# Gated cross-attention with a top-two mixture-of-experts feed-forward layer

A Trainium2 kernel in raw Bass, and a series of changes to it. Each change is traced through the code, then its result is given.

The kernel attends from eight token tiles of 128 rows to their contexts, then routes each token to two of sixteen experts. Each engine runs its own instruction stream, and named semaphores order the streams. The tensor engine walks `SLOTS` slots. In them it issues `scores_q` (for the row maxima), `scores_k` (transposed scores for the exponentials), `weigh_values`, small transposes and projections called jobs, and the expert matmuls `up` and `down`. The eight PSUM banks are reused by table: `emptied(j)` names the semaphore and count that say a job's bank has been read (for a `kv` job only its key rows), and `job` waits for it, and after a `kv` job for `v_ok` too, before the next job in that bank. Row maxima are split into two parts in `mt`, transposed by the `MT` jobs, and copied into rows `3 * QR:KR` of `q4`, so the `scores_k` matmul subtracts them.

## The inputs

The reference program's inputs, by name, type and shape:

~~~text
x: float32 [8, 128, 256]
ctx_2048: float32 [8, 128, 256]
mask_SxS2_bc0: bool [128, 128]
mask_BxS2_bk0: bool [8, 128]
g_xattn: float32 [1]
g_ffn: float32 [1]
L0_xattn_Wq: float32 [256, 256]
L0_xattn_bq: float32 [256]
L0_xattn_Wk: float32 [64, 256]
L0_xattn_bk: float32 [64]
L0_xattn_Wv: float32 [64, 256]
L0_xattn_bv: float32 [64]
L0_xattn_Wo: float32 [256, 256]
L0_xattn_bo: float32 [256]
L0_ffn_router_w: float32 [256, 16]
L0_ffn_gate_w: float32 [16, 256, 96]
L0_ffn_up_w: float32 [16, 256, 96]
L0_ffn_down_w: float32 [16, 96, 256]
~~~

## The kernel

This version passes the check below. Parts that the changes do not touch are left out, as marked.

~~~python
import numpy as np
from contextlib import ExitStack
import concourse.bass as bass
from concourse import mybir
P = 128
NB = 8
L = 128
NT = NB * L
D = 256
DC = D // P
HD = 8
G = 8
R = 4
GH = G // 2
QR = GH * HD
NQ = 2
TH = NT // NQ
TPH = NB // NQ
E = 16
F = 96
EPS = 1e-5
BIG = float(2 ** 100)
SCALE = 1.0 / float(np.sqrt(np.float32(HD)))
VW = 32
KR = 3 * QR + 2 * G
SQ_BANK = (0, 1, 5)
KZ = 3
LEAD = 12
RAMP = (8, 9, 11, 13, 15, 17, 19)
CH = NB * G
FT = E * F // P
UL = 3
WR = 4
CR = 3
GUC = 2 * DC * P
C_ID, C_G, C_IOTA, C_EPS, C_MH, C_E, C_N = 0, 128, 144, 160, 168, 176, 180
# ... lines 37 to 41 left out
ALU = mybir.AluOpType
ACT = mybir.ActivationFunctionType
X = mybir.AxisListType.X
def group_of(i):
    return 2 * (i % 4) + i // 4
# ... lines 47 to 59 left out
def expert_rows():
    e = np.arange(2 * E)[:, None] % E
    return (np.arange(FT * P)[None, :] // F == e).astype(np.bool_)
def build(nc, x, ctx_in, m_qk, m_pad, g_x, g_f, Wq, bq, Wk, bk, Wv, bv, Wo, bo, Rw, Gw, Uw, Dw, consts, pick, out):
    es = ExitStack()
    with es:
        def sb(name, shape, dt=F32):
            return es.enter_context(nc.sbuf_tensor(name, shape, dt))
        def sem(name):
            return es.enter_context(nc.semaphore(name))
# ... lines 70 to 79 left out
        NQW, NKW = DC * D, DC * P
# ... lines 81 to 88 left out
        NBC = 2 * R + 5
# ... lines 90 to 107 left out
        stats = sb("stats", [P, NB, 6])
        mv = sb("mv", [P, NB, 2])
        vare = sb("vare", [P, NB])
        rstd = sb("rstd", [P, NB])
        nmr = sb("nmr", [P, NB])
        mneg = sb("mneg", [P, R, G])
        mt = sb("mt", [P, R, KR], F32R)
        pT = sb("pT", [P, 2, G // 2, R * L])
        o_sb = sb("o_sb", [P, R * L])
        rden = sb("rden", [P, R, G])
        an = sb("an", [P, G, R, HD])
        aT = [sb(f"aT{i}", [P, DC, L], F32R) for i in range(2)]
        s16 = vT
# ... lines 121 to 143 left out
        def gu_view(t, flat):
            return t[:].rearrange(flat)[:, 0:WR * GUC].rearrange("p (s m c f) -> p s m c f", s=WR, m=2, c=DC)
# ... lines 146 to 149 left out
        comb_d = nc.dram_tensor("comb_d", (E, NT), F32).ap()
        bank = [es.enter_context(nc.psum_tensor(f"bank{i}", [P, 512], F32)) for i in range(8)]
# ... lines 152 to 163 left out
        rep_used = sem("rep_used")
        d_comb = [sem(f"d_comb{h}") for h in range(NQ)]
        var_ok = sem("var_ok")
        rstd_ok = sem("rstd_ok")
        xn_ok = sem("xn_ok")
        brow_ok = sem("brow_ok")
        d_qn = [sem(f"d_qn{r}") for r in range(R)]
        d_qc = [sem(f"d_qc{h}") for h in range(NQ)]
        d_kd = sem("d_kd")
        near_hi = sem("near_hi")
        far_hi = sem("far_hi")
        k_near = sem("k_near")
        q_near = sem("q_near")
        job_done = sem("job_done")
        job_hi = sem("job_hi")
# ... lines 179 to 204 left out
        PHASE_A = [("wkv",), ("c", 0, 0), ("c", 0, 1), ("wq",), ("x", 0, 0), ("x", 0, 1), ("bias",), ("kv", 0),
                   ("q", 0, 0), ("q", 0, 1), ("MT", 0)]
        AT_SLOT = {("vn", 0): 0, ("c", 1, 0): 0, ("c", 1, 1): 1, ("kv", 1): 3, ("x", 1, 0): 7, ("x", 1, 1): 8,
                   ("q", 1, 0): 9, ("q", 1, 1): 10, ("wo",): 12, ("vn", 1): 16}
        NORM_SLOT = {}
        for b in range(NB):
            if b:
                AT_SLOT["MT", b] = G * b - 3
            at = {0: (10, 13, 15, 18, 19), NB - 1: (9, 10, 12, 14, 15)}.get(b, (10, 12, 14, 18, 19))
            for j, k in zip((("TO", b), ("AT", b), ("WO", b), None, ("YT", b)), at):
                if j:
                    AT_SLOT[j] = G * b + k
                else:
                    NORM_SLOT[b] = G * b + k
        ROUTE = {"SC": (48, 73), "SN": (49, 75), "best": (51, 76), "weights": (53, 77), "CT": (55, 79)}
        for k in ("SC", "SN", "CT"):
            for h in range(NQ):
                AT_SLOT[k, h] = ROUTE[k][h]
        ORDER = [(t, h) for h in range(NQ) for t in range(WR)] + [(t, h) for t in range(WR, FT) for h in range(NQ)]
        LASTN = {t: max(n for n, (u, _) in enumerate(ORDER) if u == t) for t in range(FT)}
        UP_SLOT = {0: 64, 1: 66, 2: 70, 3: 74, 4: 77, 5: 80, 6: 81}
        WEIGH_SLOT = {0: 66, 1: 70, 2: 74, 3: 77, 4: 83}
        DOWN_SLOT = {0: 68, 1: 72, 2: 76, 3: 78}
        SLOTS = 84
        LATER = sorted(AT_SLOT, key=lambda j: AT_SLOT[j])
        JOBS = PHASE_A + LATER
        NA = len(PHASE_A)
# ... lines 232 to 237 left out
        ln = {j: n for n, j in enumerate(j for j in JOBS if j[0] not in ("MT", "q", "kv"))}
        def emptied(j):
            if j[0] == "MT":
                return mt_ok, j[1] + 1
            if j[0] == "q":
                return q_lo, DC * j[1] + j[2] + 1
            if j[0] == "kv":
                return k_ok, 2 * (j[1] + 1)
            return job_lo, ln[j] + 1
        A_BANK = (2, 3, 4, 5, 6, 7, 2, 4, 3, 6, 7, 7)
        BANK = {j: A_BANK[n] if n < NA else 6 + n % 2 for n, j in enumerate(JOBS)}
        def jbank(j):
            return bank[BANK[j]]
        def before(j):
            same = [k for k in JOBS[:jn[j]] if BANK[k] == BANK[j]]
            return same[-1] if same else None
        def issued(s):
            if s < 0:
                return G
            return RAMP[s] if s < len(RAMP) else min(CH, LEAD + s + 1)
        def ahead(s):
            return range(issued(s - 1), issued(s))
        def jobs_at(s):
            return [j for j in LATER if AT_SLOT.get(j) == s]
        def takes_at(s):
            return jobs_at(s - 1)
        def toks(t):
            return slice(t * L, (t + 1) * L)
        def half(h):
            return slice(h * TH, (h + 1) * TH)
        NEAR, FAR = slice(0, L), slice(L, TH)
        def pieces(t):
            out_, at = [], P * t
            while at < P * (t + 1):
                e = at // F
                n = min((e + 1) * F, P * (t + 1)) - at
                out_.append((e, at - e * F, at - e * F + n, at - P * t))
                at += n
            return out_
        block = es.enter_context(nc.Block())
        @block.sync
        def _(sp):
# ... lines 280 to 291 left out
            sp.dma_start(bperm[2 * R + 2:2 * R + 3, :].rearrange("a (u n) -> a u n", u=2),
                         bv.rearrange("(a n) -> a n", a=1).unsqueeze(1).to_broadcast([1, 2, 64])).then_inc(d_b, 16)
            sp.dma_start(gate[:, 0:1], g_x.rearrange("(a n) -> a n", a=1).to_broadcast([P, 1])).then_inc(d_gate, 16)
            sp.dma_start(gate[:, 1:2], g_f.rearrange("(a n) -> a n", a=1).to_broadcast([P, 1])).then_inc(d_gate, 16)
            sp.dma_start(bo_b[:], bo.rearrange("(a n) -> a n", a=1).to_broadcast([P, D])).then_inc(d_bo, 16)
            sp.dma_start(pad_u[:], m_pad.rearrange("(a b) k -> a (b k)", a=1).to_broadcast([P, NB * L])).then_inc(d_mask, 16)
            sp.dma_start(mqk_u[:], m_qk).then_inc(d_mask, 16)
            def copy_near(r):
                sp.wait_ge(near_hi, 2 + 2 * (r + 1))
                sp.dma_start(q4[2 * QR:3 * QR, :, r, NEAR].bitcast(F32), q4[0:QR, :, r, NEAR].bitcast(F32)).then_inc(d_qn[r], 16)
            def spread_queries(h):
                at = FAR if h == 0 else slice(0, TH)
                to = slice(h * TH + at.start, h * TH + at.stop)
                if h == 0:
                    sp.wait_ge(far_hi, 2 + DC)
                else:
                    sp.wait_ge(job_hi, hn["q", 1, DC - 1] + 1)
                for k, qc in ((0, qc_hi[h]), (2, qc_hi[h]), (1, qc_lo[:])):
                    if k == 1:
                        sp.wait_ge(*emptied(("q", h, DC - 1)))
                    for i in range(4):
                        sp.dma_start(q4[k * QR:(k + 1) * QR, i % 2, i // 2::2, to].bitcast(F32),
                                     qc[i * QR:(i + 1) * QR, :, at].bitcast(F32)).then_inc(d_qc[h], 16)
# ... lines 315 to 317 left out
            sp.dma_start(c_sb[:, TPH:NB, :], ctx_in[TPH:NB].rearrange("b p d -> p b d")).then_inc(d_ctx, 16)
            sp.dma_start(wo_n[:], Wo.rearrange("(o p) d -> p o d", p=P)).then_inc(d_wo, 16)
            sp.dma_start(rw_n[:], Rw.rearrange("(c p) e -> p c e", p=P)).then_inc(d_rw, 16)
            for r in range(R):
                copy_near(r)
            sp.wait_ge(far_hi, 2)
            sp.dma_start(k4[QR:2 * QR, :, FAR].bitcast(F32), k4[0:QR, :, FAR].bitcast(F32)).then_inc(d_kd, 16)
            spread_queries(0)
            sp.wait_ge(job_hi, hn["kv", 1] + 2)
            sp.dma_start(k4[QR:2 * QR, :, TH:NT].bitcast(F32), k4[0:QR, :, TH:NT].bitcast(F32)).then_inc(d_kd, 16)
            spread_queries(1)
            sp.wait_ge(job_done, jn["c", 1, 1] + 1)
            sp.wait_ge(mask_ok, 2)
            def load_tile(t):
                if t >= WR:
                    sp.wait_ge(wd_ok, t - WR + 1)
                s = t % WR
                for m, W in enumerate((Gw, Uw)):
                    for e, f0, f1, at in pieces(t):
                        sp.dma_start(raw_gu[:, s, m, :, at:at + f1 - f0],
                                     W[e, :, f0:f1].rearrange("(c p) f -> p c f", p=P)).then_inc(d_raw[s], 16)
                sp.dma_start(raw_d[:, s], Dw.rearrange("e f d -> (e f) d")[t * P:(t + 1) * P]).then_inc(d_raw[s], 16)
            def repeat_weights(n):
                t, h = ORDER[n]
                if t == 0:
                    sp.wait_ge(*emptied(("CT", h)))
                    sp.dma_start(comb_d[:, half(h)], comb_t[:, half(h)]).then_inc(d_comb[h], 16)
                    sp.wait_ge(d_comb[h], 16)
                if n >= CR:
                    sp.wait_ge(rep_used, n - CR + 1)
                for e, f0, f1, at in pieces(t):
                    sp.dma_start(c_rep[at:at + f1 - f0, n % CR],
                                 comb_d[e:e + 1, half(h)].to_broadcast([f1 - f0, TH])).then_inc(d_rep[n % CR], 16)
            for t in range(2 * WR):
                load_tile(t)
# ... lines 353 to 367 left out
        def _(pool):
            n_own = [0]
            def step(ins):
                n_own[0] += 1
                ins.then_inc(pool_step, 1)
                pool.wait_ge(pool_step, n_own[0])
            def inverse_deviation(k, t0, n):
                pool.wait_ge(var_ok, k + 1)
                step(pool.tensor_tensor(vare[:, t0:t0 + n], mv[:, t0:t0 + n, 1], cst[:, C_EPS:C_EPS + n], ALU.add))
                power = pool.tensor_tensor(rstd[:, t0:t0 + n], vare[:, t0:t0 + n], cst[:, C_MH:C_MH + n], ALU.pow)
                if k:
                    step(power)
                    step(pool.tensor_tensor(nmr[:, t0:t0 + n], mv[:, t0:t0 + n, 0], rstd[:, t0:t0 + n], ALU.mult))
                    pool.tensor_scalar(nmr[:, t0:t0 + n], nmr[:, t0:t0 + n], -1.0, None, ALU.mult).then_inc(rstd_ok, 1)
                else:
                    power.then_inc(rstd_ok, 1)
# ... lines 384 to 391 left out
            pool.memset(mt[:].bitcast(F32), 0.0)
            pool.tensor_copy(ident_b[:], ident).then_inc(pool_init, 1)
            def separate_keys(b):
                if b >= KZ:
                    pool.wait_ge(st_done, G * (b - KZ + 1))
                s = b % KZ
                for hf in range(2):
                    if b < 2:
                        pool.wait_ge(k_near if b == 0 else k_ok, hf + 1)
                    if b in (1, TPH):
                        pool.wait_ge(d_kd, 16 * (1 + b // TPH))
                    g = slice(GH * hf, GH * (hf + 1))
                    ins = pool.tensor_tensor(
                        kz[0:KR, s, g],
                        k4[0:KR, hf, toks(b)].bitcast(F32).unsqueeze(1).to_broadcast([KR, GH, L]),
                        cst[0:KR, C_G + GH * hf:C_G + GH * (hf + 1)].unsqueeze(2).to_broadcast([KR, GH, L]), ALU.mult)
                    ins.then_inc(kz_ok, 1)
            pool.wait_ge(masks_f, 2)
# ... lines 410 to 412 left out
            pool.tensor_tensor(cmask[:, 1:NB], padf[:, L:NB * L].rearrange("p (b k) -> p b k", b=NB - 1),
                               mqk[:].unsqueeze(1).to_broadcast([P, NB - 1, L]), ALU.add).then_inc(mask_ok, 1)
            separate_keys(1)
            separate_keys(2)
# ... lines 417 to 420 left out
            def add_bias(b):
                pool.tensor_tensor(xb_sb[:, b], x_sb[:, b], bo_b[:], ALU.add).then_inc(xb_ok, 1)
            add_bias(0)
            add_bias(1)
            def split_weights(t):
                s = t % WR
                pool.wait_ge(d_raw[s], raw_count[t])
                if t == 0:
                    pool.wait_ge(job_done, jn["kv", 1] + 1)
                    pool.wait_ge(d_qc[1], 16 * 3 * 4)
                gu = raw_gu[:, s]
                if t >= WR:
                    pool.wait_ge(u_done, LASTN[t - WR] + 1)
                step(pool.tensor_tensor(w_gu[0][:, s], gu, zero[:].unsqueeze(2).unsqueeze(3).to_broadcast([P, 2, DC, P]), ALU.add))
                pool.tensor_tensor(w_gu[1][:, s], gu, w_gu[0][:, s].bitcast(F32), ALU.subtract).then_inc(w_ok, 1)
                if t >= WR:
                    pool.wait_ge(y_done, 2 * (LASTN[t - WR] + 1))
                step(pool.tensor_tensor(w_d[0][:, s], raw_d[:, s], zero[:].to_broadcast([P, D]), ALU.add))
                pool.tensor_tensor(w_d[1][:, s], raw_d[:, s], w_d[0][:, s].bitcast(F32), ALU.subtract).then_inc(wd_ok, 1)
            for b in range(NB):
                if b + KZ < NB:
                    if b + KZ == TPH:
                        pool.wait_ge(*emptied(("kv", 1)))
                    separate_keys(b + KZ)
                if b == 1:
                    pool.memset(rw[0][:].bitcast(F32), 0.0)
                    pool.memset(rw[1][:].bitcast(F32), 0.0).then_inc(pool_init, 1)
                if b + 2 < NB:
                    add_bias(b + 2)
                if b in (2, 3, 4, 5):
                    split_weights(b - 2)
                inverse_deviation(NQ + b, b, 1)
                if b in (TPH, NB - 1):
                    h = b // (NB - 1)
                    t4 = slice(h * TPH, (h + 1) * TPH)
                    pool.wait_ge(dif_ok, h + 1)
                    pool.tensor_tensor(e2[:, t4], cst[:, C_E:C_E + TPH], dif[:, t4], ALU.pow).then_inc(e2_ok, 1)
            for t in range(WR, FT):
                split_weights(t)
        @block.scalar
        def _(sc):
            sc.dma_start(cst[:], consts).then_inc(d_cst, 16)
            sc.dma_start(wkv_n[0:64, :], Wk).then_inc(d_wkv, 16)
            sc.dma_start(wkv_n[64:128, :], Wv).then_inc(d_wkv, 16)
            def high(j):
# ... lines 466 to 481 left out
                        if hf == 0:
                            ins.then_inc(job_hi, 1)
                elif k == "q":
                    ins = nc.scalar.activation(qc_hi[1][:, j[2]], ps[:], ACT.Identity,
                                               bias=bias[:, 2 * R + 3 + j[2]:2 * R + 4 + j[2]])
                elif k == "MT":
                    rows = slice(3 * QR, KR)
                    src = ps[rows, :].rearrange("p (r q) -> p r q", r=R)
                    nc.scalar.copy(q4[rows, 0, :, toks(j[1])], src)
                    nc.scalar.copy(q4[rows, 1, :, toks(j[1])], src).then_inc(mt_ok, 1)
                    return
                elif k == "AT":
                    if j[1]:
                        sc.wait_ge(job_done, jn["WO", j[1] - 1] + 1)
                    ins = nc.scalar.copy(aT[0][:], ps[:, 0:D].rearrange("p (c q) -> p c q", c=DC))
                elif k == "YT":
                    ins = nc.scalar.copy(xT[0][:, :, toks(j[1])], ps[:, 0:D].rearrange("p (c q) -> p c q", c=DC))
                ins.then_inc(job_hi, 1)
            def keys_high(at, done):
                for hf in range(2):
                    nc.scalar.activation(k4[0:QR, hf, at], jbank(("kv", 0))[QR * hf:QR * (hf + 1), at],
                                         ACT.Identity, bias=bias[QR * hf:QR * (hf + 1), 2 * R + hf:2 * R + hf + 1]).then_inc(done, 1)
            def queries_near_high(c):
                sc.wait_ge(job_done, jn["q", 0, c] + 1)
                for i in range(4):
                    hf, r, src = i % 2, 2 * c + i // 2, QR * i
                    nc.scalar.activation(q4[0:QR, hf, r, NEAR], jbank(("q", 0, c))[src:src + QR, NEAR], ACT.Identity,
                                         bias=bias[src:src + QR, hf * R + r:hf * R + r + 1]).then_inc(near_hi, 1)
            def take_values(h):
                nc.scalar.activation(vT[64:128, half(h)], jbank(("kv", h))[64:128, :], ACT.Identity,
                                     bias=bias[64:128, 2 * R + 2:2 * R + 3]).then_inc(v_ok, 1)
            for j in PHASE_A:
                if j == ("kv", 0):
                    sc.wait_ge(d_gate, 32)
                    nc.scalar.activation(tg[:], gate[:], ACT.Tanh).then_inc(tg_ok, 1)
                    sc.wait_ge(*emptied(("bias",)))
                    sc.wait_ge(pool_init, 1)
                    sc.wait_ge(job_done, jn[j] + 1)
# ... lines 520 to 525 left out
                    for c in range(DC):
                        sc.wait_ge(q_near, 2 * (c + 1))
                        nc.scalar.activation(qc_hi[0][:, c, FAR], jbank(("q", 0, c))[:, FAR], ACT.Identity,
                                             bias=bias[:, 2 * R + 3 + c:2 * R + 4 + c]).then_inc(far_hi, 1)
                if j in hn:
                    high(j)
            high(("MT", 0))
            def copy_o(b):
                sc.wait_ge(pv_done, 2 * b + 2)
                if b:
                    sc.wait_ge(job_done, jn["TO", b - 1] + 1)
                nc.scalar.copy(o_sb[:], bank[4][:]).then_inc(o_ok, 1)
            def normalise(k, t):
                sc.wait_ge(rstd_ok, k + 1)
                nc.scalar.activation(xn[:, t], x_sb[:, t], ACT.Identity, bias=nmr[:, t:t + 1], scale=rstd[:, t:t + 1]).then_inc(xn_ok, 1)
            def silu(n):
                sc.wait_ge(g_done, n + 1)
                if n >= 2:
                    sc.wait_ge(u_free, n - 1)
                nc.scalar.activation(act_g[:, n % 2], bank[0][:], ACT.Silu).then_inc(a_ok, 1)
            for s in range(SLOTS):
                for j in takes_at(s):
# ... lines 548 to 574 left out
        def _(ve):
            n_own = [0]
            def own(ins):
                n_own[0] += 1
                return ins.then_inc(vec, 1)
            def settle():
                ve.wait_ge(vec, n_own[0])
            def statistics(t0, n):
                for t in range(t0, t0 + n):
                    own(nc.vector.bn_stats(stats[:, t], x_sb[:, t]))
                settle()
                for t in range(t0, t0 + n):
                    ins = nc.vector.bn_aggr(mv[:, t], stats[:, t])
                ins.then_inc(var_ok, 1)
            def normalise(k, t0, n):
                ve.wait_ge(rstd_ok, k + 1)
                for t in range(t0, t0 + n):
                    ins = nc.vector.tensor_scalar(xn[:, t], x_sb[:, t], mv[:, t, 0:1], rstd[:, t:t + 1],
                                                  ALU.subtract, ALU.mult)
                ins.then_inc(xn_ok, 1)
            def minus(dst, ps, hi):
                return nc.vector.tensor_tensor(dst, ps, hi.bitcast(F32), ALU.subtract)
            def minus_biased(dst, ps, col, hi):
                return nc.vector.scalar_tensor_tensor(dst, ps, col, hi.bitcast(F32), ALU.add, ALU.subtract)
            def keys_low(at, hi, n, done):
                for hf in range(2):
                    ve.wait_ge(hi, n + hf + 1)
                    if at == NEAR:
                        nc.vector.tensor_copy(k4[QR:2 * QR, hf, at], k4[0:QR, hf, at].bitcast(F32))
                    minus_biased(k4[2 * QR:3 * QR, hf, at], jbank(("kv", 0))[QR * hf:QR * (hf + 1), at],
                                 bias[0:QR, 2 * R + hf:2 * R + hf + 1], k4[0:QR, hf, at]).then_inc(done, 1)
            def queries_near_low(c, parts):
                for i in parts:
                    ve.wait_ge(near_hi, 2 + 4 * c + i + 1)
                    hf, r, src = i % 2, 2 * c + i // 2, QR * i
                    ins = minus_biased(q4[QR:2 * QR, hf, r, NEAR], jbank(("q", 0, c))[src:src + QR, NEAR],
                                       bias[0:QR, hf * R + r:hf * R + r + 1], q4[0:QR, hf, r, NEAR])
                    if hf:
                        ins.then_inc(q_near, 1)
            def queries_low(h, c, at):
                minus_biased(qc_lo[:, c, at], jbank(("q", h, c))[:, at], bias[:, 2 * R + 3 + c:2 * R + 4 + c],
                             qc_hi[h][:, c, at]).then_inc(q_lo, 1)
            def take(j):
# ... lines 618 to 635 left out
                elif k == "kv":
                    s = half(j[1])
                    for hf in range(2):
                        ve.wait_ge(job_hi, hn[j] + hf + 1)
                        minus_biased(k4[2 * QR:3 * QR, hf, s], ps[QR * hf:QR * (hf + 1), :],
                                     bias[0:QR, 2 * R + hf:2 * R + hf + 1], k4[0:QR, hf, s]).then_inc(k_ok, 1)
                    return
                elif k == "vn":
# ... lines 644 to 653 left out
                elif k == "TO":
                    b = j[1]
                    v = ps[:].rearrange("p (r g c) -> p r g c", r=R, c=VW // 2)
                    if b:
                        ve.wait_ge(*emptied(("TO", b - 1)))
                        ve.wait_ge(job_done, jn["AT", b - 1] + 1)
                    own(nc.vector.reciprocal(rden[:], v[:, :, :, HD]))
# ... lines 661 to 680 left out
                if k == "WO":
                    ve.wait_ge(*emptied(j))
                    statistics(j[1], 1)
            ve.wait_ge(d_x0, 16)
# ... lines 685 to 698 left out
            nc.vector.tensor_copy(bperm[0:2 * R + 2, QR:P].rearrange("p (u n) -> p u n", n=QR),
                                  bperm[0:2 * R + 2, 0:QR].unsqueeze(1).to_broadcast([2 * R + 2, P // QR - 1, QR])).then_inc(brow_ok, 1)
            take(("x", 0, 0))
            take(("x", 0, 1))
# ... lines 703 to 709 left out
            def row_max(n):
                r, hf = n % G // 2, n % 2
                ve.wait_ge(s_done, n + 1)
                if n >= G:
                    ve.wait_ge(m_parts, n // G)
                nc.vector.tensor_reduce(mneg[:, r, 4 * hf:4 * hf + 4], bank[SQ_BANK[n % 3]][:].rearrange("p (g k) -> p g k", g=4),
                                        X, ALU.max, negate=True).then_inc(max_ok, 1)
            def max_parts(b):
                ve.wait_ge(max_ok, G * (b + 1))
                if b:
                    ve.wait_ge(job_done, jn["MT", b - 1] + 1)
                else:
                    ve.wait_ge(pool_init, 3)
                own(nc.vector.tensor_copy(mt[:, :, 3 * QR:3 * QR + G], mneg[:]))
                settle()
                nc.vector.tensor_tensor(mt[:, :, 3 * QR + G:KR], mneg[:], mt[:, :, 3 * QR:3 * QR + G].bitcast(F32), ALU.subtract).then_inc(m_parts, 1)
            def best_two(h):
                ve.wait_ge(*emptied(("SN", h)))
                tiles = range(h * TPH, (h + 1) * TPH)
                t4 = slice(h * TPH, (h + 1) * TPH)
                for t in tiles:
                    own(nc.vector.max(top[:, t], sn[:, t]))
                settle()
                nc.vector.tensor_tensor(dif[:, t4], top[:, t4, 1], top[:, t4, 0], ALU.subtract).then_inc(dif_ok, 1)
                for t in tiles:
                    own(nc.vector.max_index(topi[:, t], top[:, t], sn[:, t]))
                settle()
                own(nc.vector.tensor_copy(topf[:, t4, 0:2], topi[:, t4, 0:2]))
                settle()
                iota = cst[:, C_IOTA:C_IOTA + E].unsqueeze(1).to_broadcast([P, TPH, E])
                for i, cb in enumerate((cb1, cb2)):
                    own(nc.vector.tensor_tensor(cb[:, t4], iota, topf[:, t4, i].unsqueeze(2).to_broadcast([P, TPH, E]),
                                                ALU.is_equal))
            def expert_weights(h):
                t4 = slice(h * TPH, (h + 1) * TPH)
                ve.wait_ge(e2_ok, h + 1)
                own(nc.vector.tensor_scalar(den2[:, t4], e2[:, t4], 1.0, None, ALU.add))
                settle()
# ... lines 748 to 755 left out
                settle()
                nc.vector.tensor_tensor(comb[:, t4], cb1[:, t4], cb2[:, t4], ALU.add).then_inc(comb_ok, 1)
            def gated(n):
                ve.wait_ge(a_ok, n + 1)
                ve.wait_ge(u_done, n + 1)
                if n == 0:
                    ve.wait_ge(pv_done, 2 * NB)
                if n >= UL:
                    ve.wait_ge(rep_used, n - UL + 1)
                nc.vector.tensor_tensor(h_su[:, n % UL], act_g[:, n % 2], bank[1][:], ALU.mult).then_inc(u_free, 1)
            def weigh(n):
                ve.wait_ge(u_free, n + 1)
                ve.wait_ge(d_rep[n % CR], rep_count[n])
                if n:
                    ve.wait_ge(h_ok, n)
                nc.vector.tensor_tensor(h_all, h_su[:, n % UL], c_rep[:, n % CR], ALU.mult).then_inc(rep_used, 1)
                ve.wait_ge(rep_used, n + 1)
                if n >= 2:
                    ve.wait_ge(y_done, 2 * (n - 1))
                own(nc.vector.tensor_copy(hh[:, n % 2], h_all))
                settle()
                nc.vector.tensor_tensor(hl[:, n % 2], h_all, hh[:, n % 2].bitcast(F32), ALU.subtract).then_inc(h_ok, 1)
            for n in range(G):
                row_max(n)
                if n == 0:
                    queries_near_low(1, (0, 1))
                if n == 2:
                    queries_near_low(1, (2, 3))
                if n == 3:
                    for c in range(DC):
                        ve.wait_ge(far_hi, 2 + c + 1)
                        queries_low(0, c, FAR)
            max_parts(0)
            keys_low(FAR, far_hi, 0, k_ok)
            ve.wait_ge(d_x, 32)
            for s in range(SLOTS):
                if s < TPH:
                    own(nc.vector.bn_stats(stats[:, TPH + s], x_sb[:, TPH + s]))
                if s == TPH - 1:
                    settle()
# ... lines 796 to 798 left out
                if s == 20:
# ... lines 800 to 802 left out
                    settle()
                    nc.vector.tensor_tensor(rw[1][:, :, 0:E], rw_n[:], rw[0][:, :, 0:E].bitcast(F32), ALU.subtract).then_inc(rw_ok, 1)
                for j in takes_at(s):
                    if j[0] != "MT":
# ... lines 807 to 827 left out
            for y in range(NB // 2):
                ve.wait_ge(y_done, 2 * (len(ORDER) - NQ + y // 2) + y % 2 + 1)
                for t in (2 * y, 2 * y + 1):
                    ins = nc.vector.tensor_tensor(x_sb[:, t], bank[2 + y][:, t % 2 * D:(t % 2 + 1) * D], x_sb[:, t], ALU.add)
                ins.then_inc(fin_ok, 1)
        @block.tensor
        def _(pe):
            def mm(dst, a, b, start, stop):
                return nc.tensor.matmul(dst, a, b, start=start, stop=stop, skip_group_check=True)
            def three(dst, st, mv_, chunks, first=True):
                terms = [(st[0], mv_[0]), (st[0], mv_[1]), (st[1], mv_[0])]
                last = None
                for c in range(chunks):
                    for k, (a, b) in enumerate(terms):
                        last = mm(dst, a(c), b(c), first and c == 0 and k == 0, c == chunks - 1 and k == 2)
                return last
            def job(j):
                if before(j) is not None:
                    pe.wait_ge(*emptied(before(j)))
                    if before(j)[0] == "kv":
                        pe.wait_ge(v_ok, before(j)[1] + 1)
# ... lines 849 to 878 left out
                elif k == "kv":
                    pe.wait_ge(*emptied(("c", j[1], 1)))
                    ins = three(ps[:], [lambda c, i=i: wkv[i][:, c] for i in range(2)],
                                [lambda c, i=i: cT[i][:, c, half(j[1])] for i in range(2)], DC)
                elif k == "q":
                    pe.wait_ge(*emptied(("x", j[1], 1)))
                    ins = three(ps[:], [lambda c, i=i: wq[i][:, c, j[2] * P:(j[2] + 1) * P] for i in range(2)],
                                [lambda c, i=i: xT[i][:, c, half(j[1])] for i in range(2)], DC)
                elif k == "MT":
                    pe.wait_ge(m_parts, j[1] + 1)
                    for r in range(R):
                        ins = nc.tensor.transpose(ps[0:KR, r * L:(r + 1) * L], mt[:, r].bitcast(F32), ident)
                elif k == "TO":
                    pe.wait_ge(o_ok, j[1] + 1)
                    for r in range(R):
                        ins = nc.tensor.transpose(ps[:, r * P:(r + 1) * P], o_sb[:, r * L:(r + 1) * L], ident)
                elif k == "AT":
                    pe.wait_ge(*emptied(("TO", j[1])))
                    a = an[:].rearrange("p g r d -> p (g r d)")
                    for c in range(DC):
                        ins = nc.tensor.transpose(ps[:, c * L:(c + 1) * L], a[:, c * P:(c + 1) * P], ident)
                elif k == "WO":
                    pe.wait_ge(*emptied(("AT", j[1])))
                    ins = three(ps[:, 0:D], [lambda c, i=i: aT[i][:, c] for i in range(2)],
                                [lambda c, i=i: wo[i][:, c] for i in range(2)], DC)
# ... lines 904 to 907 left out
                elif k == "SC":
                    pe.wait_ge(*emptied(("YT", (j[1] + 1) * TPH - 1)))
                    pe.wait_ge(rw_ok, 1)
                    ins = three(ps[:], [lambda c, i=i: rw[i][:, c] for i in range(2)],
                                [lambda c, i=i: xT[i][:, c, half(j[1])] for i in range(2)], DC)
                elif k == "SN":
                    pe.wait_ge(*emptied(("SC", j[1])))
                    for t in range(TPH):
                        ins = nc.tensor.transpose(ps[:, t * E:(t + 1) * E], s16[0:E, toks(j[1] * TPH + t)], ident[0:E, 0:E])
                elif k == "CT":
                    pe.wait_ge(comb_ok, j[1] + 1)
                    for t in range(TPH):
                        ins = nc.tensor.transpose(ps[0:E, toks(t)], comb[:, j[1] * TPH + t], ident)
# ... lines 921 to 923 left out
            def scores_q(n):
                b, r, hf = n // G, n % G // 2, n % 2
                if n >= 3:
                    pe.wait_ge(max_ok, n - 2)
                if n % G < 2:
                    pe.wait_ge(kz_ok, 2 * b + hf + 1)
                if b == 0 and hf == 0:
                    pe.wait_ge(q_near, r + 1)
                    pe.wait_ge(d_qn[r], 16)
                if n == G:
                    pe.wait_ge(mask_ok, 2)
                if n in (G, TPH * G):
                    pe.wait_ge(d_qc[b // TPH], 16 * 3 * 4)
                s, g4, ps = b % KZ, slice(4 * hf, 4 * hf + 4), bank[SQ_BANK[n % 3]]
                mm(ps[:], q4[0:3 * QR, hf, r, toks(b)], kz[0:3 * QR, s, g4].rearrange("p g k -> p (g k)"), True, False)
                mm(ps[:], ident_b[:], cmask[:, b].unsqueeze(1).to_broadcast([P, 4, L]), False, True).then_inc(s_done, 1)
            def scores_k(n):
                b, g = n // G, group_of(n % G)
                if n >= 2:
                    pe.wait_ge(p_done, n - 1)
                if g == 0:
                    pe.wait_ge(*emptied(("MT", b)))
                s, ps = b % KZ, bank[2 + n % 2][:].rearrange("p (r q) -> p r q", r=R)
                mm(ps, cmask[:, b], ident_b[:].unsqueeze(1).to_broadcast([P, R, L]), True, False)
                mm(ps, kz[0:KR, s, g], q4[0:KR, g // GH, :, toks(b)], False, True).then_inc(st_done, 1)
            def weigh_values(b, sub):
                pe.wait_ge(p_done, G * b + 4 * sub + 4)
                if sub == 0:
                    pe.wait_ge(*((o_ok, b) if b else emptied(("kv", 0))))
                for j in range(4):
                    ins = mm(bank[4][VW * j:VW * (j + 1), :], vz[:, b, 2 * j + sub], pT[:, sub, j], sub == 0, sub == 1)
                ins.then_inc(pv_done, 1)
            def up(n):
                t, h = ORDER[n]
                s = t % WR
                pe.wait_ge(w_ok, t + 1)
                pe.wait_ge(*emptied(("YT", (h + 1) * TPH - 1)))
                if n == 0:
                    pe.wait_ge(max_ok, CH)
                for m, done, free in ((0, g_done, a_ok), (1, u_done, u_free)):
                    if n:
                        pe.wait_ge(free, n)
                    three(bank[m][:], [lambda c, i=i: w_gu[i][:, s, m, c] for i in range(2)],
                          [lambda c, i=i: xT[i][:, c, half(h)] for i in range(2)], DC).then_inc(done, 1)
            def down(n):
                t, h = ORDER[n]
# ... lines 970 to 976 left out
                for u in range(TPH):
                    ins = three(bank[2 + (h * TPH + u) // 2][:, u % 2 * D:(u % 2 + 1) * D],
                                [lambda c, i=i: (hh, hl)[i][:, n % 2, toks(u)] for i in range(2)],
                                [lambda c, i=i: w_d[i][:, s] for i in range(2)], 1, first=(t == 0 and u % 2 == 0))
                    if u % 2:
                        ins.then_inc(y_done, 1)
            pe.wait_ge(mask_ok, 1)
            pe.wait_ge(pool_init, 3)
            for n in range(G):
                scores_q(n)
            job(("MT", 0))
            for s in range(SLOTS):
                if s < CH:
                    scores_k(s)
                for n in ahead(s):
                    scores_q(n)
                if s % G == 5 and s < CH:
                    weigh_values(s // G, 0)
                if s % G == 0 and 0 < s <= CH:
                    weigh_values(s // G - 1, 1)
                for j in jobs_at(s):
                    job(j)
                for n, at in UP_SLOT.items():
                    if s == at:
                        up(n)
                for n, at in DOWN_SLOT.items():
                    if s == at:
                        down(n)
            for n in range(len(DOWN_SLOT), len(ORDER)):
                if n + UL < len(ORDER):
                    up(n + UL)
                down(n)
_INS = ['x', 'ctx_2048', 'mask_SxS2_bc0', 'mask_BxS2_bk0', 'g_xattn', 'g_ffn', 'L0_xattn_Wq', 'L0_xattn_bq',
        'L0_xattn_Wk', 'L0_xattn_bk', 'L0_xattn_Wv', 'L0_xattn_bv', 'L0_xattn_Wo', 'L0_xattn_bo',
        'L0_ffn_router_w', 'L0_ffn_gate_w', 'L0_ffn_up_w', 'L0_ffn_down_w']
def kernel(**inputs):
# ... lines 1013 to 1016 left out
    for name in _INS:
        a = np.ascontiguousarray(inputs[name])
        arrays[f"in_{name}"] = a
        args.append(nc.dram_tensor(f"in_{name}", a.shape, mybir.dt.from_np(a.dtype), kind="ExternalInput").ap())
    c = shape_constants()
    arrays["shape_constants"] = c
    args.append(nc.dram_tensor("shape_constants", c.shape, F32, kind="ExternalInput").ap())
    c = expert_rows()
    arrays["expert_rows"] = c
    args.append(nc.dram_tensor("expert_rows", c.shape, U8, kind="ExternalInput").ap())
    args.append(nc.dram_tensor("out_0", (NB, L, D), F32, kind="ExternalOutput").ap())
# ... lines 1028 to 1031 left out
~~~

## The check

Each version is built for the chip and then run in the instruction-level simulator with its race detector on. The run must end, and the outputs must be finite and agree with the reference within bounds. A version can fail by a data race (a PSUM bank conflict among them), a semaphore race, a deadlock, NaN or inf, wrong values, a read of memory that it has not written, or a refusal by the build. The simulator fills memory that was never written with NaN and refuses most reads of bytes that still belong to an earlier tile.

## Change 1, to the kernel above

~~~diff
--- before.py
+++ after.py
@@ -111,7 +111,7 @@
         rstd = sb("rstd", [P, NB])
         nmr = sb("nmr", [P, NB])
         mneg = sb("mneg", [P, R, G])
-        mt = sb("mt", [P, R, KR], F32R)
+        mt = sb("mt", [P, R, P // R], F32R)
         pT = sb("pT", [P, 2, G // 2, R * L])
         o_sb = sb("o_sb", [P, R * L])
         rden = sb("rden", [P, R, G])
@@ -169,7 +169,7 @@
         brow_ok = sem("brow_ok")
         d_qn = [sem(f"d_qn{r}") for r in range(R)]
         d_qc = [sem(f"d_qc{h}") for h in range(NQ)]
-        d_kd = sem("d_kd")
+        d_kd = [sem(f"d_kd{h}") for h in range(NQ)]
         near_hi = sem("near_hi")
         far_hi = sem("far_hi")
         k_near = sem("k_near")
@@ -265,7 +265,7 @@
             return slice(t * L, (t + 1) * L)
         def half(h):
             return slice(h * TH, (h + 1) * TH)
-        NEAR, FAR = slice(0, L), slice(L, TH)
+        NEAR, FAR = slice(0, 2 * L), slice(2 * L, TH)
         def pieces(t):
             out_, at = [], P * t
             while at < P * (t + 1):
@@ -321,10 +321,10 @@
             for r in range(R):
                 copy_near(r)
             sp.wait_ge(far_hi, 2)
-            sp.dma_start(k4[QR:2 * QR, :, FAR].bitcast(F32), k4[0:QR, :, FAR].bitcast(F32)).then_inc(d_kd, 16)
+            sp.dma_start(k4[QR:2 * QR, :, FAR].bitcast(F32), k4[0:QR, :, FAR].bitcast(F32)).then_inc(d_kd[0], 16)
             spread_queries(0)
             sp.wait_ge(job_hi, hn["kv", 1] + 2)
-            sp.dma_start(k4[QR:2 * QR, :, TH:NT].bitcast(F32), k4[0:QR, :, TH:NT].bitcast(F32)).then_inc(d_kd, 16)
+            sp.dma_start(k4[QR:2 * QR, :, TH:NT].bitcast(F32), k4[0:QR, :, TH:NT].bitcast(F32)).then_inc(d_kd[1], 16)
             spread_queries(1)
             sp.wait_ge(job_done, jn["c", 1, 1] + 1)
             sp.wait_ge(mask_ok, 2)
@@ -396,10 +396,10 @@
                     pool.wait_ge(st_done, G * (b - KZ + 1))
                 s = b % KZ
                 for hf in range(2):
-                    if b < 2:
+                    if b in (0, 2):
                         pool.wait_ge(k_near if b == 0 else k_ok, hf + 1)
-                    if b in (1, TPH):
-                        pool.wait_ge(d_kd, 16 * (1 + b // TPH))
+                    if b in (2, TPH):
+                        pool.wait_ge(d_kd[b // TPH], 16)
                     g = slice(GH * hf, GH * (hf + 1))
                     ins = pool.tensor_tensor(
                         kz[0:KR, s, g],
@@ -485,10 +485,10 @@
                     ins = nc.scalar.activation(qc_hi[1][:, j[2]], ps[:], ACT.Identity,
                                                bias=bias[:, 2 * R + 3 + j[2]:2 * R + 4 + j[2]])
                 elif k == "MT":
-                    rows = slice(3 * QR, KR)
-                    src = ps[rows, :].rearrange("p (r q) -> p r q", r=R)
-                    nc.scalar.copy(q4[rows, 0, :, toks(j[1])], src)
-                    nc.scalar.copy(q4[rows, 1, :, toks(j[1])], src).then_inc(mt_ok, 1)
+                    for r in range(R):
+                        src = ps[r * P // R:r * P // R + 2 * G, 0:L].unsqueeze(1).to_broadcast([2 * G, 2, L])
+                        ins = nc.scalar.copy(q4[3 * QR:KR, :, r, toks(j[1])], src)
+                    ins.then_inc(mt_ok, 1)
                     return
                 elif k == "AT":
                     if j[1]:
@@ -720,9 +720,9 @@
                     ve.wait_ge(job_done, jn["MT", b - 1] + 1)
                 else:
                     ve.wait_ge(pool_init, 3)
-                own(nc.vector.tensor_copy(mt[:, :, 3 * QR:3 * QR + G], mneg[:]))
+                own(nc.vector.tensor_copy(mt[:, :, 0:G], mneg[:]))
                 settle()
-                nc.vector.tensor_tensor(mt[:, :, 3 * QR + G:KR], mneg[:], mt[:, :, 3 * QR:3 * QR + G].bitcast(F32), ALU.subtract).then_inc(m_parts, 1)
+                nc.vector.tensor_tensor(mt[:, :, G:2 * G], mneg[:], mt[:, :, 0:G].bitcast(F32), ALU.subtract).then_inc(m_parts, 1)
             def best_two(h):
                 ve.wait_ge(*emptied(("SN", h)))
                 tiles = range(h * TPH, (h + 1) * TPH)
@@ -781,11 +781,10 @@
                     queries_near_low(1, (0, 1))
                 if n == 2:
                     queries_near_low(1, (2, 3))
-                if n == 3:
-                    for c in range(DC):
-                        ve.wait_ge(far_hi, 2 + c + 1)
-                        queries_low(0, c, FAR)
             max_parts(0)
+            for c in range(DC):
+                ve.wait_ge(far_hi, 2 + c + 1)
+                queries_low(0, c, FAR)
             keys_low(FAR, far_hi, 0, k_ok)
             ve.wait_ge(d_x, 32)
             for s in range(SLOTS):
@@ -886,8 +885,7 @@
                                 [lambda c, i=i: xT[i][:, c, half(j[1])] for i in range(2)], DC)
                 elif k == "MT":
                     pe.wait_ge(m_parts, j[1] + 1)
-                    for r in range(R):
-                        ins = nc.tensor.transpose(ps[0:KR, r * L:(r + 1) * L], mt[:, r].bitcast(F32), ident)
+                    ins = nc.tensor.transpose(ps[:, 0:L], mt[:].rearrange("p r m -> p (r m)").bitcast(F32), ident)
                 elif k == "TO":
                     pe.wait_ge(o_ok, j[1] + 1)
                     for r in range(R):
@@ -932,7 +930,7 @@
                     pe.wait_ge(d_qn[r], 16)
                 if n == G:
                     pe.wait_ge(mask_ok, 2)
-                if n in (G, TPH * G):
+                if n in (2 * G, TPH * G):
                     pe.wait_ge(d_qc[b // TPH], 16 * 3 * 4)
                 s, g4, ps = b % KZ, slice(4 * hf, 4 * hf + 4), bank[SQ_BANK[n % 3]]
                 mm(ps[:], q4[0:3 * QR, hf, r, toks(b)], kz[0:3 * QR, s, g4].rearrange("p g k -> p (g k)"), True, False)
~~~

The change packs the row-maximum parts in `mt` for one transpose per tile, widens `NEAR` to two tiles, splits `d_kd` in two, and moves `queries_low(0, c, FAR)` behind `max_parts(0)`. Two things are to be checked: whether every read of the second tile's `q4` and `k4` follows its writes, and whether `scores_k(1)` writes `bank[3]` only after `queries_low` has read it.

`NEAR` is now columns 0 to 255, tiles 0 and 1. In `q4`, `queries_near_high` fills rows 0:32 of them, `queries_near_low` rows 32:64 and `copy_near(r)` rows 64:96. `scores_q` waits at `b == 0 and hf == 0` for `q_near` `r + 1` and `d_qn[r]` 16, so scores 0 to 7 have collected all four `r` before score 8 reads tile 1. In `k4`, `keys_low` with `at == NEAR` writes rows 32:96 of both tiles before each `k_near` increment. `separate_keys` waits for `k_near` 1 and 2 at tile 0, ahead of tile 1 on the pool queue. Tile 2 carries the `FAR` waits: `k_ok`, `d_kd[0]` and `d_qc[0]`.

`scores_k(1)` runs at slot 1 and writes `bank[3]`, the bank of `("q", 0, 0)`. At slot 0 the tensor engine issues `("c", 1, 0)`, job 12, in `bank[6]` after `("q", 0, 1)`; `pe.wait_ge(*emptied(before(j)))` is there `q_lo` 2. Both `queries_low` calls have then completed. They need `far_hi` 4 and `max_parts(0)`, which rests on scores 0 to 7, all issued before slot 0.

Verdict: it passes the check.

Result: the version passed the check.

## Change 2, on top of change 1

~~~diff
--- before.py
+++ after.py
@@ -210,18 +210,19 @@
         for b in range(NB):
             if b:
                 AT_SLOT["MT", b] = G * b - 3
-            at = {0: (10, 13, 15, 18, 19), NB - 1: (9, 10, 12, 14, 15)}.get(b, (10, 12, 14, 18, 19))
+            at = {0: (10, 13, 15, 18, 19), NB - 1: (9, 11, 13, 15, 16)}.get(b, (10, 12, 14, 18, 19))
             for j, k in zip((("TO", b), ("AT", b), ("WO", b), None, ("YT", b)), at):
                 if j:
                     AT_SLOT[j] = G * b + k
                 else:
                     NORM_SLOT[b] = G * b + k
-        ROUTE = {"SC": (48, 73), "SN": (49, 75), "best": (51, 76), "weights": (53, 77), "CT": (55, 79)}
+        ROUTE = {"SC": (48, 73), "SN": (49, 75), "best": (52, 76), "weights": (55, 77), "CT": (58, 79)}
         for k in ("SC", "SN", "CT"):
             for h in range(NQ):
                 AT_SLOT[k, h] = ROUTE[k][h]
         ORDER = [(t, h) for h in range(NQ) for t in range(WR)] + [(t, h) for t in range(WR, FT) for h in range(NQ)]
         LASTN = {t: max(n for n, (u, _) in enumerate(ORDER) if u == t) for t in range(FT)}
+        GATE_SLOT = 57
         UP_SLOT = {0: 64, 1: 66, 2: 70, 3: 74, 4: 77, 5: 80, 6: 81}
         WEIGH_SLOT = {0: 66, 1: 70, 2: 74, 3: 77, 4: 83}
         DOWN_SLOT = {0: 68, 1: 72, 2: 76, 3: 78}
@@ -437,6 +438,10 @@
                     pool.wait_ge(y_done, 2 * (LASTN[t - WR] + 1))
                 step(pool.tensor_tensor(w_d[0][:, s], raw_d[:, s], zero[:].to_broadcast([P, D]), ALU.add))
                 pool.tensor_tensor(w_d[1][:, s], raw_d[:, s], w_d[0][:, s].bitcast(F32), ALU.subtract).then_inc(wd_ok, 1)
+            def second_over_first(h):
+                t4 = slice(h * TPH, (h + 1) * TPH)
+                pool.wait_ge(dif_ok, h + 1)
+                pool.tensor_tensor(e2[:, t4], cst[:, C_E:C_E + TPH], dif[:, t4], ALU.pow).then_inc(e2_ok, 1)
             for b in range(NB):
                 if b + KZ < NB:
                     if b + KZ == TPH:
@@ -449,12 +454,11 @@
                     add_bias(b + 2)
                 if b in (2, 3, 4, 5):
                     split_weights(b - 2)
+                if b == TPH + 1:
+                    second_over_first(0)
                 inverse_deviation(NQ + b, b, 1)
-                if b in (TPH, NB - 1):
-                    h = b // (NB - 1)
-                    t4 = slice(h * TPH, (h + 1) * TPH)
-                    pool.wait_ge(dif_ok, h + 1)
-                    pool.tensor_tensor(e2[:, t4], cst[:, C_E:C_E + TPH], dif[:, t4], ALU.pow).then_inc(e2_ok, 1)
+            second_over_first(1)
+            pool.wait_ge(comb_ok, NQ)
             for t in range(WR, FT):
                 split_weights(t)
         @block.scalar
@@ -939,6 +943,8 @@
                 b, g = n // G, group_of(n % G)
                 if n >= 2:
                     pe.wait_ge(p_done, n - 1)
+                if n == 1:
+                    pe.wait_ge(*emptied(("q", 0, 0)))
                 if g == 0:
                     pe.wait_ge(*emptied(("MT", b)))
                 s, ps = b % KZ, bank[2 + n % 2][:].rearrange("p (r q) -> p r q", r=R)
@@ -951,14 +957,15 @@
                 for j in range(4):
                     ins = mm(bank[4][VW * j:VW * (j + 1), :], vz[:, b, 2 * j + sub], pT[:, sub, j], sub == 0, sub == 1)
                 ins.then_inc(pv_done, 1)
-            def up(n):
+            def up(n, parts=(0, 1)):
                 t, h = ORDER[n]
                 s = t % WR
                 pe.wait_ge(w_ok, t + 1)
                 pe.wait_ge(*emptied(("YT", (h + 1) * TPH - 1)))
                 if n == 0:
                     pe.wait_ge(max_ok, CH)
-                for m, done, free in ((0, g_done, a_ok), (1, u_done, u_free)):
+                for m in parts:
+                    done, free = ((g_done, a_ok), (u_done, u_free))[m]
                     if n:
                         pe.wait_ge(free, n)
                     three(bank[m][:], [lambda c, i=i: w_gu[i][:, s, m, c] for i in range(2)],
@@ -978,11 +985,19 @@
                                 [lambda c, i=i: w_d[i][:, s] for i in range(2)], 1, first=(t == 0 and u % 2 == 0))
                     if u % 2:
                         ins.then_inc(y_done, 1)
+            def keep_busy(count):
+                for _ in range(count):
+                    mm(bank[2][:, 0:P], ident_b[:], ident_b[:], True, True)
             pe.wait_ge(mask_ok, 1)
             pe.wait_ge(pool_init, 3)
+            pe.wait_ge(*emptied(("bias",)))
+            keep_busy(24)
             for n in range(G):
                 scores_q(n)
+                keep_busy(3)
+            keep_busy(18)
             job(("MT", 0))
+            keep_busy(18)
             for s in range(SLOTS):
                 if s < CH:
                     scores_k(s)
@@ -990,12 +1005,16 @@
                     scores_q(n)
                 if s % G == 5 and s < CH:
                     weigh_values(s // G, 0)
+                if s == UP_SLOT[0]:
+                    up(0, (1,))
                 if s % G == 0 and 0 < s <= CH:
                     weigh_values(s // G - 1, 1)
+                if s == GATE_SLOT:
+                    up(0, (0,))
                 for j in jobs_at(s):
                     job(j)
                 for n, at in UP_SLOT.items():
-                    if s == at:
+                    if n and s == at:
                         up(n)
                 for n, at in DOWN_SLOT.items():
                     if s == at:
~~~

The change adds `keep_busy` matmuls, issues the two halves of `up(0)` separately, shifts routing slots, moves the `e2` powers, and adds waits on `q_lo` and `comb_ok`. Two things are to be checked: whether `bank[2]` holds nothing still needed whenever `keep_busy` writes it, and whether the pool engine's waits on `dif_ok` and `comb_ok` can be met without its own later instructions.

`A_BANK` gives `bank[2]` to `wkv` and `bias`; the next user is `scores_k(0)`. Every `keep_busy` stands behind `pe.wait_ge(*emptied(("bias",)))`, `job_lo` 7, and before slot 0. Scores 0 to 7 use banks 0, 1 and 5, and `MT` 0 uses `bank[7]`. `scores_k(0)` then overwrites all 512 columns with `start` true. The Trainium skill, page "TensorE: Matmul & The Clock Gate", states that matmuls complete in program order, so no filler product survives.

`second_over_first(0)` runs at `b == 5` and waits for `dif_ok` 1 from `best_two(0)`, slot 52. That needs `SN` at 49 and `SC` at 48, hence `YT` 3 at 43, whose deviation the pool engine gives at `b == 3`; `separate_keys(7)` came at `b == 4`. `YT` 5, at slot 59, is not needed. `second_over_first(1)` needs `YT` 7, served at `b == 7`. `comb_ok` 2 comes from `expert_weights(1)`, slot 77, after `e2_ok` 2, already issued. `UP_SLOT` ends at `up(6)`, so the slots use weight tiles 0 to 3 only, split at `b` 2 to 5.

Verdict: it passes the check.

Result: the version passed the check.

## Change 3, on top of change 2

~~~diff
--- before.py
+++ after.py
@@ -934,7 +934,7 @@
                     pe.wait_ge(d_qn[r], 16)
                 if n == G:
                     pe.wait_ge(mask_ok, 2)
-                if n in (2 * G, TPH * G):
+                if n in (G, TPH * G):
                     pe.wait_ge(d_qc[b // TPH], 16 * 3 * 4)
                 s, g4, ps = b % KZ, slice(4 * hf, 4 * hf + 4), bank[SQ_BANK[n % 3]]
                 mm(ps[:], q4[0:3 * QR, hf, r, toks(b)], kz[0:3 * QR, s, g4].rearrange("p g k -> p (g k)"), True, False)
@@ -943,8 +943,6 @@
                 b, g = n // G, group_of(n % G)
                 if n >= 2:
                     pe.wait_ge(p_done, n - 1)
-                if n == 1:
-                    pe.wait_ge(*emptied(("q", 0, 0)))
                 if g == 0:
                     pe.wait_ge(*emptied(("MT", b)))
                 s, ps = b % KZ, bank[2 + n % 2][:].rearrange("p (r q) -> p r q", r=R)
~~~

The change makes the tensor engine wait for `d_qc[0]` at the first scores of tile 1 instead of tile 2, and removes the wait on `emptied(("q", 0, 0))` from `scores_k`. Two things are to be checked: whether the `d_qc[0]` wait at its new place can always be met, and whether `scores_k(1)` writes `bank[3]` only after `queries_low(0, 0, FAR)` has read it.

Score 8 is issued at slot 1, since `ahead(1)` is `range(8, 9)`. There the tensor engine waits for `d_qc[0]` 192, which the twelve transfers of `spread_queries(0)` supply at 16 each. The sync engine reaches them after `copy_near` and `far_hi` 2, then waits for `far_hi` 4 and `q_lo` 2. `far_hi` 4 follows `q_near` 4, which the vector engine gives after `row_max(2)`. `q_lo` 2 follows `max_parts(0)`, which needs `max_ok` 8. Scores 0 to 7 suffice for all of these, and they are issued before slot 0; score 8 feeds none of them. Score 16 reads tile 2 later in the same stream.

`scores_k(1)` has no wait left: `n >= 2` is false and `group_of(1)` is 2. It writes `bank[3]`, which `queries_low(0, 0, FAR)` reads before raising `q_lo` to 1. At slot 0, `jobs_at(0)` includes `("c", 1, 0)`, index 12 in `JOBS`, in `bank[6]`. Its predecessor there is `("q", 0, 1)`, so `job` waits for `q_lo` 2. The tensor engine passes that wait before slot 1, so the read of `bank[3]` is complete.

Verdict: it passes the check.

Result: the version passed the check.

## Change 4, on top of change 2

~~~diff
--- before.py
+++ after.py
@@ -985,19 +985,11 @@
                                 [lambda c, i=i: w_d[i][:, s] for i in range(2)], 1, first=(t == 0 and u % 2 == 0))
                     if u % 2:
                         ins.then_inc(y_done, 1)
-            def keep_busy(count):
-                for _ in range(count):
-                    mm(bank[2][:, 0:P], ident_b[:], ident_b[:], True, True)
             pe.wait_ge(mask_ok, 1)
             pe.wait_ge(pool_init, 3)
-            pe.wait_ge(*emptied(("bias",)))
-            keep_busy(24)
             for n in range(G):
                 scores_q(n)
-                keep_busy(3)
-            keep_busy(18)
             job(("MT", 0))
-            keep_busy(18)
             for s in range(SLOTS):
                 if s < CH:
                     scores_k(s)
@@ -1005,16 +997,12 @@
                     scores_q(n)
                 if s % G == 5 and s < CH:
                     weigh_values(s // G, 0)
-                if s == UP_SLOT[0]:
-                    up(0, (1,))
                 if s % G == 0 and 0 < s <= CH:
                     weigh_values(s // G - 1, 1)
-                if s == GATE_SLOT:
-                    up(0, (0,))
                 for j in jobs_at(s):
                     job(j)
                 for n, at in UP_SLOT.items():
-                    if n and s == at:
+                    if s == at:
                         up(n)
                 for n, at in DOWN_SLOT.items():
                     if s == at:
~~~

The change removes the `keep_busy` matmuls with the wait on `emptied(("bias",))` before them, and issues both halves of `up(0)` together at slot 64 again. Two things are to be checked: whether `scores_k(0)` writes `bank[2]` only after the `bias` job's result has been read, and whether `up(0)` still runs once, with `bank[0]` and `bank[1]` free and `g_done` and `u_done` counted correctly.

`bias` has `bank[2]` in `A_BANK`, and its reading ends with `job_lo` 7, which is `emptied(("bias",))`. The scalar engine waits for that count in its `("kv", 0)` branch and comes to `high(("MT", 0))` only afterwards, where `mt_ok` rises to 1. The Trainium skill, page "PSUM — Partial Sum Buffer", states that the scalar queue is a strict FIFO. `group_of(0)` is 0, so `scores_k(0)` waits for `emptied(("MT", 0))`, `mt_ok` 1, ahead of its first matmul into `bank[2]`. The write follows the read along this chain.

`UP_SLOT[0]` is 64, and the loop `for n, at in UP_SLOT.items():` is now the only caller of `up(0)`. With `parts` at `(0, 1)` it fills `bank[0]` and `bank[1]` and raises `g_done` and `u_done` once each, the counts that `silu(0)` and `gated(0)` await. Its wait for `max_ok` 64 covers score 63, the last in `bank[0]`, and score 61, the last in `bank[1]`; all scores are issued by slot 51. `w_ok` 1 comes from `split_weights(0)` at `b == 2`. `up(1)`, at slot 66, waits for `a_ok` 1 and `u_free` 1.

Verdict: it passes the check.

Result: the version passed the check.

## Change 5, to the kernel above

~~~diff
--- before.py
+++ after.py
@@ -781,11 +781,10 @@
                     queries_near_low(1, (0, 1))
                 if n == 2:
                     queries_near_low(1, (2, 3))
-                if n == 3:
-                    for c in range(DC):
-                        ve.wait_ge(far_hi, 2 + c + 1)
-                        queries_low(0, c, FAR)
             max_parts(0)
+            for c in range(DC):
+                ve.wait_ge(far_hi, 2 + c + 1)
+                queries_low(0, c, FAR)
             keys_low(FAR, far_hi, 0, k_ok)
             ve.wait_ge(d_x, 32)
             for s in range(SLOTS):
~~~

The change moves the vector engine's `queries_low(0, c, FAR)` calls from the fourth step of the first `row_max` loop to after `max_parts(0)`. Two things are to be checked: whether `scores_k(1)` writes `bank[3]` only after `queries_low(0, 0, FAR)` has read it, and whether the later increments of `q_lo` leave `spread_queries(0)` and the waits on `d_qc[0]` free of a cycle.

`("q", 0, 0)` lies in `bank[3]`, and `scores_k(1)` writes that bank at slot 1 with no wait of its own. In slot 0 the tensor engine issues `("c", 1, 0)`, index 12 in `JOBS`, in `bank[6]`. The job before it in that bank is `("q", 0, 1)`, so `pe.wait_ge(*emptied(before(j)))` waits for `q_lo` 2. Only after both `queries_low(0, c, FAR)` calls does `q_lo` stand at 2, and the tensor engine reaches slot 1 behind that wait. The read of `bank[3]` therefore comes first.

`q_lo` now rises after `max_parts(0)`, which waits for `max_ok` 8 and `pool_init` 3. `max_ok` 8 rests on scores 0 to 7, which wait for `q_near`, `d_qn` and `kz_ok` 2, never for `d_qc[0]`. `far_hi` 4 follows `q_near` 4, given after `row_max(2)`. With `far_hi` 4 and `q_lo` 2, `spread_queries(0)` issues twelve transfers and brings `d_qc[0]` to 192. The first wait for that count is at score 8, in slot 1. `keys_low(FAR, far_hi, 0, k_ok)` still follows on the vector queue and waits for `far_hi` 2 only. No link leads back to score 8.

Verdict: it passes the check.

Result: the version passed the check.

## Change 6, on top of change 1

~~~diff
--- before.py
+++ after.py
@@ -939,6 +939,8 @@
                 b, g = n // G, group_of(n % G)
                 if n >= 2:
                     pe.wait_ge(p_done, n - 1)
+                if n == 1:
+                    pe.wait_ge(*emptied(("q", 0, 0)))
                 if g == 0:
                     pe.wait_ge(*emptied(("MT", b)))
                 s, ps = b % KZ, bank[2 + n % 2][:].rearrange("p (r q) -> p r q", r=R)
@@ -978,11 +980,19 @@
                                 [lambda c, i=i: w_d[i][:, s] for i in range(2)], 1, first=(t == 0 and u % 2 == 0))
                     if u % 2:
                         ins.then_inc(y_done, 1)
+            def keep_busy(count):
+                for _ in range(count):
+                    mm(bank[2][:, 0:P], ident_b[:], ident_b[:], True, True)
             pe.wait_ge(mask_ok, 1)
             pe.wait_ge(pool_init, 3)
+            pe.wait_ge(*emptied(("bias",)))
+            keep_busy(24)
             for n in range(G):
                 scores_q(n)
+                keep_busy(3)
+            keep_busy(18)
             job(("MT", 0))
+            keep_busy(18)
             for s in range(SLOTS):
                 if s < CH:
                     scores_k(s)
~~~

The change adds `keep_busy` matmuls into `bank[2]` around the first scores, preceded by a wait on `emptied(("bias",))`, and makes `scores_k(1)` wait for `emptied(("q", 0, 0))`. Two things are to be checked: whether `bank[2]` holds no result still needed while `keep_busy` writes it, and whether the two new waits can be met without work that the tensor engine issues after them.

`A_BANK` puts `wkv` and `bias` in `bank[2]`; the next user is `scores_k(0)` at slot 0. `pe.wait_ge(*emptied(("bias",)))` waits for `job_lo` 7, the count for the seven jobs `wkv` to `bias`, so the bias result has been read before the first filler write. From there to slot 0 the other writes go to banks 0, 1 and 5 (`scores_q`) and 7 (`MT` 0). `scores_k(0)` opens its group with `start` true over all 512 columns and keeps none of the filler products. `ident_b` is read behind `pool_init` 3, as `scores_q` reads it.

`job_lo` 7 covers only `PHASE_A` jobs. The vector engine's slot loop takes `LATER` jobs alone, so these seven takes need no slot of the tensor engine, and the scalar engine itself waits for that count in its `("kv", 0)` branch. `scores_k(1)` waits for `q_lo` 1 from `queries_low(0, 0, FAR)`. That call needs `far_hi` 3, which follows `q_near` 2, and `max_parts(0)`, which needs scores 0 to 7, issued before slot 0. `("c", 1, 0)` in slot 0 already waits for `q_lo` 2.

Verdict: it passes the check.

Result: the version passed the check.

## Change 7, on top of change 6

~~~diff
--- before.py
+++ after.py
@@ -485,10 +485,10 @@
                     ins = nc.scalar.activation(qc_hi[1][:, j[2]], ps[:], ACT.Identity,
                                                bias=bias[:, 2 * R + 3 + j[2]:2 * R + 4 + j[2]])
                 elif k == "MT":
-                    for r in range(R):
-                        src = ps[r * P // R:r * P // R + 2 * G, 0:L].unsqueeze(1).to_broadcast([2 * G, 2, L])
-                        ins = nc.scalar.copy(q4[3 * QR:KR, :, r, toks(j[1])], src)
-                    ins.then_inc(mt_ok, 1)
+                    rows = slice(3 * QR, KR)
+                    src = ps[rows, :].rearrange("p (r q) -> p r q", r=R)
+                    nc.scalar.copy(q4[rows, 0, :, toks(j[1])], src)
+                    nc.scalar.copy(q4[rows, 1, :, toks(j[1])], src).then_inc(mt_ok, 1)
                     return
                 elif k == "AT":
                     if j[1]:
~~~

The change makes the scalar engine's `MT` branch copy rows `3 * QR:KR` of all columns of `ps` into `q4` with two copies, instead of four row groups with one copy each. Two things are to be checked: whether the `MT` transpose writes every column of `ps` that the copies read, and whether rows `3 * QR:KR` of `ps` hold the maximum parts for each `r`.

`MT` issues one transpose into `ps[:, 0:L]`, columns 0:128 of its bank. The copies read `ps[rows, :]`, 512 columns split as `p (r q)`. Columns 128:512, taken for `r` 1 to 3, hold what earlier jobs left there.

`mt` has 32 columns for each `r`, so transposed row `32 * r + m` holds part `m` of `r`. Rows 96:112 carry the parts of `r` 3 alone, and the copies hand them to `r` 0.

A shift that is equal for all keys cancels in the quotient, so its size matters. `MT` 4 is job 34, in `bank[6]`. There `YT` 1, `WO` 1 and `AT` 1 used columns 0:256, but `TO` 1 wrote all 512. Columns 256:512 still hold tile 1's unnormalised sums, including the denominators that `reciprocal` reads at `HD`: positive sums over up to 128 keys, for `r` 2 and 3 taken without their maxima. `scores_k(32)` adds two such entries per query of `r` 2 and 3 to the scores in `bank[2]`. An fp32 exponential overflows near 88, so wherever such sums carry a score times `SCALE` past that, the exponentials of that bank for `pT` become infinite.

Verdict: it produces NaN or inf.

Result: the version produced NaN or inf.

~~~text
NonfiniteError: dt.float32@bank2_set:[[512, 128], [1, 512]]_acted has 10292 nonfinite elements, 15.704345703125%
~~~
